# A change to a kernel

A Trainium2 kernel in raw Bass. Each change is traced through the code before it is run; then its result is given, and at the end why.

## The inputs

From the reference program:

~~~python
kernel_name = 'mk_gnn_ffn_d2_gnn_r16_3b7cc6'
~~~

The reference program's inputs, by name, type and shape:

~~~text
x: float32 [6250, 256]
src: int32 [100000]
dst: int32 [100000]
edge_type_16: int32 [100000]
edge_weight1: float32 [100000, 1]
L0_gnn_W: float32 [256, 8, 32]
L0_gnn_att_src: float32 [8, 32]
L0_gnn_att_dst: float32 [8, 32]
L0_gnn_bias: float32 [256]
L0_ffn_router_w: float32 [32, 256]
L0_ffn_router_b: float32 [32]
L0_ffn_W1: float32 [32, 256, 64]
L0_ffn_b1: float32 [32, 64]
L0_ffn_W2: float32 [32, 64, 256]
L0_ffn_b2: float32 [32, 256]
L1_gnn_weight: float32 [16, 256, 256]
L1_ffn_Wr: float32 [256, 8]
L1_ffn_br: float32 [8]
L1_ffn_W1: float32 [8, 256, 512]
L1_ffn_b1: float32 [8, 512]
L1_ffn_W2: float32 [8, 512, 256]
L1_ffn_b2: float32 [8, 256]
L1_ffn_gamma: float32 [256]
L1_ffn_beta: float32 [256]
~~~

## The kernel

This version passes the check below. Parts that the changes do not touch are left out, as marked.

~~~python
from contextlib import ExitStack, contextmanager
import concourse.bass as bass
import concourse.mybir as mybir
F32 = mybir.dt.float32
BF16 = mybir.dt.bfloat16
I32 = mybir.dt.int32
U32 = mybir.dt.uint32
ALU = mybir.AluOpType
ACT = mybir.ActivationFunctionType
AX = mybir.AxisListType.X
P = 128
N_NODES, N_EDGES, D = 6250, 100000, 256
# ... lines 13 to 18 left out
RING, AHEAD = 8, 3
RELS = 16
KD = D // P
# ... lines 22 to 39 left out
E0, H0 = 32, 64
# ... lines 41 to 46 left out
class Chain:
    def __init__(self, p, eng, sem):
        self.p, self.eng, self.sem, self.base, self.n = p, eng, sem, 0, 0
# ... lines 50 to 59 left out
    def back(self, n):
        assert self.n == n, self.n
        self.eng.sem_inc(self.sem, -n)
# ... lines 63 to 65 left out
class Program:
# ... lines 67 to 69 left out
        self.bank = [ctx.enter_context(nc.psum_tensor(f"bank{i}", [P, 512], F32)) for i in range(8)]
# ... lines 71 to 99 left out
    def alone(self, eng):
        eng.sem_inc(self.passed, 1)
    def keep(self, name, shape, dt):
        return self.ctx.enter_context(self.nc.sbuf_tensor(name, shape, dt))
    def sem(self, name):
        self.in_use.append(self.nc.alloc_semaphore(name))
        return self.in_use[-1]
# ... lines 107 to 124 left out
def search_and_project(p: Program):
    nc, a = p.nc, p.a
    RING_X = 6
# ... lines 128 to 133 left out
    with p.phase() as ctx:
# ... lines 135 to 166 left out
        wa = sb("wa", [P, KD, HROW + HEADS], F32)
# ... lines 168 to 171 left out
        xt = [sb(f"xt{u}", [P, D], F32) for u in range(RING_X)]
# ... lines 173 to 177 left out
        dst_in, w_in, att_in, edge_in = (p.sem(x) for x in ("dst_in", "w_in", "att_in", "edge_in"))
# ... lines 179 to 188 left out
        normed, turned, copied, h_psum, h_ready = (p.sem(x) for x in ("x_normed", "x_turned", "x_copied", "h_psum", "h_ready"))
# ... lines 190 to 195 left out
        def _(sp):
# ... lines 197 to 200 left out
            for k in range(KD):
                sp.dma_start(wa[:, k, 0:HROW].rearrange("p (h c) -> p h c", c=HW)[:, :, 0:HEAD_DIM],
                             a["L0_gnn_W"][k * P:(k + 1) * P]).then_inc(w_in, 16)
# ... lines 204 to 263 left out
        def _(dve):
# ... lines 265 to 278 left out
            dve.wait_ge(w_in, 16 * KD)
            for k in range(KD):
# ... lines 281 to 285 left out
            dve.sem_inc(wa_ready, 1)
# ... lines 287 to 299 left out
            def norms(lo, hi):
                for g in range(lo, hi):
                    if g >= RING_X:
                        dve.wait_ge(turned, g - RING_X + 1)
                    dve.tensor_scalar(xn[g % RING_X][:], xa[:, g, 0:D], p.ms[:, g, 0:1], p.ms[:, g, 3:4],
                                      ALU.subtract, ALU.mult).then_inc(normed, 1)
# ... lines 306 to 314 left out
            norms(0, 6)
# ... lines 316 to 318 left out
            norms(6, 12)
            inverse(1)
            chain(starts(0))
            norms(12, NEXT_AT + 1)
            starts(1).then_inc(start_ready, 1)
            norms(NEXT_AT + 1, COUNT_AT + 1)
# ... lines 325 to 334 left out
            norms(COUNT_AT + 1, ORDER_AT)
# ... lines 336 to 352 left out
            for k in range(PARTS):
# ... lines 354 to 358 left out
                norms(ORDER_AT + k, ORDER_AT + k + 1)
            norms(ORDER_AT + PARTS, NT)
            dve.wait_ge(ordered, 1)
            chain(dve.tensor_copy(p.info[:].rearrange("q f t -> q (f t)"), p.bank[4][:, 0:FIELDS * NT]))
            dve.sem_inc(info_ready, 1)
# ... lines 364 to 397 left out
        def _(pe):
# ... lines 399 to 405 left out
            def turn(g):
                pe.wait_ge(normed, g + 1)
                if g >= 2:
                    pe.wait_ge(copied, g - 1)
                for k in range(KD):
                    ins = pe.transpose(p.bank[g % 2][:, k * P:(k + 1) * P], xn[g % RING_X][:, k * P:(k + 1) * P], p.ident[:])
                ins.then_inc(turned, 1)
            def project(g):
                pe.wait_ge(copied, g + 1)
                if g >= 2:
                    pe.wait_ge(h_ready, g - 1)
                for k in range(KD):
                    ins = pe.matmul(p.bank[2 + g % 2][:, 0:HROW + HEADS], xt[g % RING_X][:, k * P:(k + 1) * P], wa[:, k, :],
                                    start=(k == 0), stop=(k == KD - 1))
# ... lines 420 to 456 left out
        def _(act):
# ... lines 458 to 462 left out
            def copy(g):
# ... lines 464 to 466 left out
                act.activation(xt[g % RING_X][:], p.bank[g % 2][:, 0:D], ACT.Copy).then_inc(copied, 1)
            def result(g):
# ... lines 469 to 472 left out
                act.activation(hrow[g % RING_X][:], ps[:, 0:HROW], ACT.Copy)
                act.activation(xa[:, g, D:REC], ps[:, HROW:HROW + HEADS], ACT.Copy).then_inc(h_ready, 1)
            root(0)
            for g in range(NT):
# ... lines 477 to 479 left out
                if g == RING_X:
                    act.wait_ge(edge_in, 48)
                    act.activation(s_pair[:, :, 1], s_wgt[:], ACT.Copy).then_inc(weight_ready, 1)
# ... lines 483 to 497 left out
def attention(p: Program):
# ... lines 499 to 501 left out
    BLOCKS = E0 * H0 // P
    BANKS = BLOCKS // 2
    PT = 2 * P
    BIG = 2.0 ** 100
    HALF = BLOCKS // 2
# ... lines 507 to 510 left out
    with p.phase() as ctx:
# ... lines 512 to 536 left out
        w1 = sb("mo_w1", [P, KD, E0 * H0], F32)
        w2 = sb("mo_w2", [P, BLOCKS, D], F32)
        b1 = sb("mo_b1", [P, BLOCKS], F32)
        b2 = sb("mo_b2", [E0, D], F32)
        rwt = sb("mo_rwt", [P, KD, E0], F32)
        rb = sb("mo_rb", [P, E0], F32)
        other = sb("mo_other", [E0, E0, H0], BF16)
        identb = sb("mo_identb", [P, P], BF16)
        stats = sb("mo_stats", [P, 2, 6], F32)
        mom = sb("mo_mom", [P, 4, 4], F32)
        stats2 = sb("mo_stats2", [P, 2, 6], F32)
        warm = sb("mo_warm", [P, 1], F32)
        xn = sb("mo_xn", [P, 2, D], F32)
        xt = sb("mo_xt", [P, KD, PT], F32)
        logits = sb("mo_logits", [P, 2, E0], F32)
        best = sb("mo_best", [P, 2, 8], F32)
        best_i = sb("mo_best_i", [P, 2, 8], U32)
        expert = sb("mo_expert", [P, 2], F32)
        hot = sb("mo_hot", [P, 2, E0], BF16)
        nots = sb("mo_nots", [E0, PT], BF16)
        ones = sb("mo_ones", [E0, PT], F32)
        ht = sb("mo_ht", [P, HALF, PT], F32)
        wr = sb("tr_wr", [P, KD, RELS * D], F32)
        xn2 = sb("tr_xn", [P, 2, D], F32)
        xt2 = sb("tr_xt", [P, KD, PT], F32)
        trow = [sb(f"tr_row{s}", [P, CW], F32) for s in range(SLOTS_T)]
        xr = sb("tr_x", [P, 2 * RING, D], F32)
        rw, b1_rows = xn[0:E0, 0, :], xn[0:BLOCKS, 1, 0:P]
        bias_in, cleared, x_taken = (p.sem(x) for x in ("gat_bias_in", "gat_cleared", "gat_x_taken"))
        idx_ready, gathered = ([p.sem(f"gat_{x}{u}") for u in range(2)] for x in ("idx_ready", "gathered"))
        summing = p.sem("gat_summing")
        scores_ready, p_ready, summed, step, setup, placed = (
# ... lines 569 to 575 stand in the diff
        x_stored, normed2, x_turned2, copied2, multiplied, evacuated, spent, wr_in, keyed = (
            p.sem(f"tr_{x}") for x in ("x_stored", "normed2", "x_turned2", "copied2", "multiplied", "evacuated", "spent",
                                       "wr_in", "keyed"))
        stored = [p.sem(f"tr_stored{s}") for s in range(SLOTS_T)]
        choosing, norming, ending = (p.sem(f"mo_{x}") for x in ("choosing", "norming", "ending"))
        block = ctx.enter_context(nc.Block())
        def items(eng, t):
            return eng.value_load(p.items[0:1, bass.ds(t, 1)], min_val=1, max_val=-(-N_EDGES // JCOL))
        def items1(eng, t):
            return eng.value_load(p.items1[0:1, bass.ds(t, 1)], min_val=1, max_val=-(-N_EDGES // COLS1[1]))
        def tail_base(eng, t):
            return eng.value_load(p.tails[0:1, bass.ds(t, 1)], min_val=0, max_val=N_EDGES)
        def column(u, j):
            return WIDTH - 1 - j if u else j
        def columns(u, lo, hi):
            return (rows[:, WIDTH - hi:WIDTH - lo, :] if u else rows[:, lo:hi, :])[:, :, 0:HROW]
        def width(g):
            return 2 if not isinstance(g, int) else 0 if not 0 <= g <= PAIRS else 1 if g == PAIRS else 2
        def slot(g):
            return g % RING if isinstance(g, int) else g & (RING - 1)
        def x_row(g, u):
            return xr[:, bass.ds(slot(g) * 2 + u, 1), :].rearrange("q o d -> q (o d)")
        def at_least(eng, sem, value):
            if not isinstance(value, int) or value > 0:
# ... lines 600 to 606 stand in the diff
            with eng.Fori(first, last) as i:
                pair(i)
        @block.sync
# ... lines 610 to 627 stand in the diff
            moved = p.x_moved.rearrange("(t q) d -> q t d", q=P)
            table = p.transformed.rearrange("(t q r) d -> t q (r d)", q=P, r=RELS)
            def store(g):
                n = width(g)
                if n:
                    sp.wait_ge(taken, g + 1)
                    sp.wait_ge(x_stored, 16 * (g + RING))
                    p.alone(sp)
                    sp.dma_start(moved[:, bass.ds(2 * g, n), :], xr[:, bass.ds(slot(g) * 2, n), :]).then_inc(x_stored, 16)
            def store_chunks(g):
                for c in range(CHUNKS_T * width(g)):
                    sp.wait_ge(evacuated, g * 2 * CHUNKS_T + c + 1)
                    p.alone(sp)
                    sp.dma_start(table[bass.ds(2 * g + c // CHUNKS_T, 1), :, c % CHUNKS_T * CW:(c % CHUNKS_T + 1) * CW]
                                 .rearrange("o q c -> (o q) c"), trow[c % SLOTS_T][:]).then_inc(stored[c % SLOTS_T], 16)
            def pair(i):
                store(i - 3)
                store_chunks(i - 4)
            in_pairs(sp, pair, 5)
            for i in range(PAIRS, PAIRS + 5):
                pair(i)
            sp.wait_ge(x_stored, 16 * (PAIRS + 1 + RING))
            for s in range(SLOTS_T):
                sp.wait_ge(stored[s], 16 * NT * CHUNKS_T // SLOTS_T)
        @block.gpsimd
        def _(pool):
# ... lines 654 to 660 left out
            def tile(i, u, t):
# ... lines 662 to 665 left out
                def gather(s):
# ... lines 667 to 678 left out
                    if s == 0:
                        pool.wait_ge(x_taken, t + 1)
# ... lines 681 to 706 left out
        def _(act):
            act.activation(rows[:, COLS1[0]:WIDTH // 2, :], p.ones[:, 0:1].unsqueeze(2).broadcast_to([P, WIDTH // 2 - COLS1[0], HT]),
                           ACT.Copy, scale=0.0).then_inc(cleared, 1)
            def exps(i, u, t):
                n = items(act, t)
                act.wait_ge(scores_ready, t + 1)
                p.alone(act)
                act.activation(columns(u, 0, WIN)[:, :, HEAD_DIM:HROW:HW], score[:, 1:, :], ACT.Exp).then_inc(p_ready, 1)
                with act.If(n > SLOTS):
                    c0 = tail_base(act, t)
                    with act.Fori(SLOTS, n) as k:
                        act.wait_ge(t_scores, c0 + k - SLOTS + 1)
                        act.activation(t_buf[:, :, HEAD_DIM:HROW:HW], t_score[:, 0:JCOL * HEADS].rearrange("q (j h) -> q j h", h=HEADS), ACT.Exp)
                        act.activation(t_fade[:], t_score[:, JCOL * HEADS:], ACT.Exp).then_inc(t_p, 1)
            def roots(i):
                lo, hi = (0 if width(i - 1) else 2), (2 + width(i - 3) if width(i - 3) else width(i - 1))
                if lo < hi:
                    act.wait_ge(varied, i)
                    p.alone(act)
                    act.activation(mom[:, lo:hi, 2], mom[:, lo:hi, 1], ACT.Sqrt, bias=p.eps[:, 0:1]).then_inc(rooted, 1)
                    act.activation(warm[:], p.eps[:], ACT.Exp)
            def turned_copy(g, turned, to, done):
                n = width(g)
                if n:
                    act.wait_ge(turned, g + 1)
                    p.alone(act)
                    act.activation(to[:, :, 0:n * P], p.bank[0][:].rearrange("q (k c) -> q k c", k=KD)[:, :, 0:n * P],
                                   ACT.Copy).then_inc(done, 1)
            def one_hot(g):
                n = width(g)
                if n:
                    at_least(act, made, g)
                    act.wait_ge(one_turned, g + 1)
                    p.alone(act)
                    act.activation(nots[:, 0:n * P], p.bank[1][0:E0, P:P + n * P], ACT.Copy, bias=-1.0)
                    act.activation(ones[:, 0:n * P], p.bank[1][0:E0, P:P + n * P], ACT.Copy).then_inc(hot_ready, 1)
            def relus(g, k):
                n = width(g)
                if n:
                    at_least(act, spent, g * BANKS + k - 3)
                    act.wait_ge(hidden, g * BANKS + k + 1)
                    p.alone(act)
                    for h in range(2):
                        b = 2 * k + h
                        ins = act.activation(ht[:, b % HALF, 0:n * P], p.bank[2 + k % 2][:, h * PT:h * PT + n * P], ACT.Relu,
                                             bias=b1[:, b:b + 1])
                    ins.then_inc(relued, 1)
            def chunk(g, c):
                if c < CHUNKS_T * width(g):
                    act.wait_ge(multiplied, g * 2 * CHUNKS_T + c + 1)
# ... lines 757 to 771 stand in the diff
                    relus(i - 2, k)
                    if EARLY_T + 1 + k < LATE_T:
                        chunk(i - 4, EARLY_T + 1 + k)
                    if k == BANKS // 2 - 1 and width(i) == 2:
                        exps(i, 1, 2 * i + 1)
                turned_copy(i - 1, x_turned, xt, copied)
                for c in range(LATE_T, 2 * CHUNKS_T):
                    chunk(i - 4, c)
                turned_copy(i - 3, x_turned2, xt2, copied2)
            in_pairs(act, pair, 5)
            for i in range(PAIRS, PAIRS + 5):
# ... lines 783 to 795 stand in the diff
                    at_least(pe, free, copies)
                    pe.wait_ge(ready, g + 1)
                    for u in range(n):
                        for k in range(KD):
                            ins = pe.transpose(p.bank[0][:, k * PT + u * P:k * PT + (u + 1) * P], x[:, u, k * P:(k + 1) * P], p.ident[:])
                    ins.then_inc(done, 1)
            def turn1(g):
                turn(g, normed, xn, copied2, g - 2, x_turned)
            def turn2(g):
                turn(g, normed2, xn2, copied, g + 3 if not isinstance(g, int) else min(g + 3, PAIRS + 1), x_turned2)
            def route(g):
                n = width(g)
                if n:
                    at_least(pe, chosen, g)
                    pe.wait_ge(copied, g + 1)
                    for u in range(n):
                        for k in range(KD):
                            ins = pe.matmul(p.bank[1][:, u * E0:(u + 1) * E0], xt[:, k, u * P:(u + 1) * P], rwt[:, k, :],
                                            start=(k == 0), stop=(k == KD - 1))
                    ins.then_inc(routed, 1)
            def one_turn(g):
                n = width(g)
                if n:
                    at_least(pe, hot_ready, g)
                    pe.wait_ge(chosen, g + 1)
                    for u in range(n):
                        ins = pe.matmul(p.bank[1][0:E0, P + u * P:P + (u + 1) * P], hot[:, u, :], identb[:], start=True, stop=True)
                    ins.then_inc(one_turned, 1)
            def into(g, k):
                n = width(g)
                if n:
                    if k == 0:
                        pe.wait_ge(hot_ready, g + 1)
                    at_least(pe, relued, g * BANKS + k - 1)
# ... lines 830 to 834 left out
                    def units(h):
                        b = 2 * k + h
                        for kd in range(KD):
                            ins = pe.matmul(to[h], w1[:, kd, b * P:(b + 1) * P], xt[:, kd, 0:n * P],
                                            start=(h == 0 and kd == 0), stop=(h == 1 and kd == KD - 1))
                        return ins
                    units(0)
                    mask(0)
                    mask(1)
                    ins = units(1)
                    ins.then_inc(hidden, 1)
            def outof(g, k):
                n = width(g)
                if n:
                    if k == 0:
                        at_least(pe, taken, g)
                    pe.wait_ge(relued, g * BANKS + k + 1)
                    for u in range(n):
                        for b in range(2 * k, 2 * k + 2):
                            ins = pe.matmul(p.bank[4 + u][:, 0:D], ht[:, b % HALF, u * P:(u + 1) * P], w2[:, b, :],
                                            start=(b == 0), stop=False)
                    ins.then_inc(spent, 1)
                    if k == BANKS - 1:
                        for u in range(n):
                            ins = pe.matmul(p.bank[4 + u][:, 0:D], ones[:, u * P:(u + 1) * P], b2[:], start=False, stop=True)
                        ins.then_inc(made, 1)
            def chunk(g, c):
                if c < CHUNKS_T * width(g):
# ... lines 863 to 868 stand in the diff
                                        start=(k == 0), stop=(k == KD - 1))
                    ins.then_inc(multiplied, 1)
            def pair(g):
                for c in range(EARLY_T):
                    chunk(g - 2, c)
                one_turn(g)
                chunk(g - 2, EARLY_T)
                for k in range(BANKS):
                    into(g, k)
                    if k >= 2:
                        outof(g, k - 2)
                    if EARLY_T + 1 + k < LATE_T:
                        chunk(g - 2, EARLY_T + 1 + k)
                    if k == BANKS // 2 - 1:
                        turn1(g + 1)
                for c in range(LATE_T, LATE_T + 1):
                    chunk(g - 2, c)
                outof(g, BANKS - 2)
                outof(g, BANKS - 1)
                for c in range(LATE_T + 1, 2 * CHUNKS_T):
                    chunk(g - 2, c)
                turn2(g - 1)
# ... lines 891 to 896 stand in the diff
        @block.vector
        def _(dve):
            chain = Chain(p, dve, setup)
            dve.memset(rows[:, WIDTH // 2:WIDTH - COLS1[0], :], 0.0).then_inc(cleared, 1)
            for u in range(2):
                dve.sem_inc(idx_ready[u], 1)
            dve.sem_inc(summed, 2)
            dve.sem_inc(x_taken, 2)
# ... lines 905 to 917 stand in the diff
            def heads(ap):
                return ap.rearrange("q (h c) -> q h c", h=HEADS)
            def choose(g):
                n = width(g)
                if not n:
                    return
                dve.wait_ge(routed, 1)
                dve.sem_inc(routed, -1)
                chain_c(dve.tensor_tensor(logits[:, 0:n, :], p.bank[1][:, 0:n * E0].rearrange("q (u e) -> q u e", e=E0),
                                          spread(rb[:], 1, [P, n, E0]), ALU.add))
                for u in range(n):
                    ins = dve.max(best[:, u, :], logits[:, u, :])
                chain_c(ins)
                for u in range(n):
                    ins = dve.max_index(best_i[:, u, :], best[:, u, :], logits[:, u, :])
                chain_c(ins)
                chain_c(dve.tensor_copy(expert[:, 0:n], best_i[:, 0:n, 0]))
                chain_c.back(CHOOSE_STEPS)
                dve.tensor_tensor(hot[:, 0:n, :], spread(expert[:, 0:n], 2, [P, n, E0]),
                                  spread(p.count[:, 0:E0], 1, [P, n, E0]), ALU.is_equal).then_inc(chosen, 1)
            def finish(g):
                n = width(g)
                if not n:
# ... lines 941 to 946 left out
                dve.sem_inc(taken, 1)
                for u in range(n):
                    ins = dve.bn_stats(stats2[:, u, :], x_row(g, u))
                chain_e(ins)
                for u in range(n):
                    ins = dve.bn_aggr(mom[:, 2 + u, 0:2], stats2[:, u, :])
                chain_e(ins)
                chain_e.back(END_STEPS)
            def norms(i):
                a, b = i - 1, i - 3
                lo, hi = (0 if width(a) else 2), (2 + width(b) if width(b) else width(a))
                if lo >= hi:
                    return
                dve.wait_ge(rooted, 1)
                dve.sem_inc(rooted, -1)
                chain_n(dve.reciprocal(mom[:, lo:hi, 3], mom[:, lo:hi, 2]))
                chain_n.back(NORM_STEPS)
                for g, m, to, ready in ((a, 0, xn, normed), (b, 2, xn2, normed2)):
                    if width(g):
                        for u in range(width(g)):
                            ins = dve.tensor_scalar(to[:, u, :], x_row(g, u), mom[:, m + u, 0:1], mom[:, m + u, 3:4],
                                                    ALU.subtract, ALU.mult)
                        ins.then_inc(ready, 1)
            def lagged(i):
# ... lines 971 to 977 stand in the diff
                degree = info(t, DEG)
                chain(dve.tensor_scalar(mask[:], place[:, u, :], degree, NEVER, ALU.is_ge, ALU.mult))
                dve.wait_ge(gathered[u], until)
                p.alone(dve)
                sc = score[:, 1:, :]
                g = columns(u, 0, WIN).rearrange("q j (h c) -> q j h c", c=HW)
                chain(dve.tensor_tensor(sc, g[:, :, :, HEAD_DIM],
                                        spread(xs[u][:, D:REC], 1, [P, WIN, HEADS]), ALU.add))
                chain(dve.scalar_tensor_tensor(sc, sc, 0.2, sc, ALU.mult, ALU.max))
                chain(dve.tensor_tensor(sc, sc, spread(mask[:], 2, [P, WIN, HEADS]), ALU.add))
                chain(dve.tensor_reduce(top[:, 0, :], score[:].rearrange("q j h -> q h j"), AX, ALU.max))
                dve.tensor_tensor(sc, sc, spread(top[:, 0, :], 1, [P, WIN, HEADS]), ALU.subtract).then_inc(scores_ready, 1)
                ranks = (rows[:, WIDTH - 1:WIDTH - 1 - WIN:-1, HROW] if u else rows[:, 0:WIN, HROW])
                chain(dve.scalar_tensor_tensor(p.win[:, bass.ds(t, 1), 0:WIN].rearrange("q o j -> q (o j)"), ranks, float(RELS), typ[u][:],
                                               ALU.mult, ALU.add))
                if i is not PAIRS:
                    chain(dve.tensor_copy(key[:], w_buf[u][:, 0::2]))
                    chain(dve.tensor_copy(p.win[:, bass.ds(t + 2, 1), WIN:].rearrange("q o j -> q (o j)"), w_buf[u][:, 1::2]))
# ... lines 996 to 1003 stand in the diff
                    return columns(u, AT[s], AT[s] + COLS[s])
                total = columns(u, 0, JCOL)
                def weigh(s):
                    m = part(s).rearrange("q j (h c) -> q j h c", c=HW)
                    dve.tensor_tensor(m[:, :, :, 0:HEAD_DIM], m[:, :, :, 0:HEAD_DIM],
                                      m[:, :, :, HEAD_DIM:HW].broadcast_to([P, COLS[s], HEADS, HEAD_DIM]), ALU.mult).then_inc(summing, 1)
                def add(s):
                    dve.wait_ge(summing, 2 * s + 1)
                    dve.tensor_tensor(total, total, columns(u, JCOL, 2 * JCOL) if s == 0 else part(s), ALU.add).then_inc(summing, 1)
                def item(s):
                    weigh(s)
                    if s >= 1:
                        add(s - 1)
                def last(s):
                    add(s)
                    dve.wait_ge(summing, 2 * s + 2)
                    dve.sem_inc(summing, -(2 * s + 2))
                in_order(dve, n, item, last)
                half = columns(u, 0, JCOL // 2)
                chain(dve.tensor_tensor(half, half, columns(u, JCOL // 2, JCOL), ALU.add))
                chain(dve.tensor_tensor(acc[:], rows[:, column(u, 0), 0:HROW], rows[:, column(u, 1), 0:HROW], ALU.add))
                dve.sem_inc(summed, 1)
                with dve.If(n > SLOTS):
# ... lines 1027 to 1030 left out
                    with dve.Fori(SLOTS, n) as k:
# ... lines 1032 to 1035 left out
                        dve.tensor_scalar(t_idx_i[:], t_key[:], RELS.bit_length() - 1, None, ALU.arith_shift_right).then_inc(t_idx, 1)
                        chain_k(dve.tensor_scalar(t_mask[:], p.count[:, 0:JCOL], t_pos[:, 1:2], NEVER, ALU.is_ge, ALU.mult))
                        dve.wait_ge(t_rows, 16 * JCOL * (c + 1))
                        ts = t_score[:, 0:JCOL * HEADS].rearrange("q (j h) -> q j h", h=HEADS)
                        tg = t_buf[:, :, 0:HROW].rearrange("q j (h c) -> q j h c", c=HW)
                        chain_k(dve.tensor_tensor(ts, tg[:, :, :, HEAD_DIM],
                                                  spread(xs[u][:, D:REC], 1, [P, JCOL, HEADS]), ALU.add))
                        chain_k(dve.scalar_tensor_tensor(ts, ts, 0.2, ts, ALU.mult, ALU.max))
                        chain_k(dve.tensor_tensor(ts, ts, spread(t_mask[:], 2, [P, JCOL, HEADS]), ALU.add))
                        chain_k(dve.tensor_reduce(t_max[:], ts.rearrange("q j h -> q h j"), AX, ALU.max))
                        chain_k(dve.tensor_tensor(top[:, 1, :], top[:, 0, :], t_max[:], ALU.max))
                        dve.tensor_tensor(ts, ts, spread(top[:, 1, :], 1, [P, JCOL, HEADS]), ALU.subtract)
                        dve.tensor_tensor(t_score[:, JCOL * HEADS:], top[:, 0, :], top[:, 1, :], ALU.subtract).then_inc(t_scores, 1)
                        dve.wait_ge(t_p, c + 1)
                        p.alone(dve)
                        chain_k(dve.tensor_copy(top[:, 0, :], top[:, 1, :]))
                        m = t_buf[:, :, 0:HROW].rearrange("q j (h c) -> q j h c", c=HW)
                        chain_k(dve.tensor_tensor(m[:, :, :, 0:HEAD_DIM], m[:, :, :, 0:HEAD_DIM],
                                                  m[:, :, :, HEAD_DIM:HW].broadcast_to([P, JCOL, HEADS, HEAD_DIM]), ALU.mult))
                        dve.tensor_reduce(t_acc[:], t_buf[:, :, 0:HROW].rearrange("q j c -> q c j"), AX, ALU.add)
                        chain_k(dve.tensor_tensor(heads(acc[:]), heads(acc[:]), spread(t_fade[:], 2, [P, HEADS, HW]), ALU.mult))
                        dve.tensor_tensor(acc[:], acc[:], t_acc[:], ALU.add).then_inc(t_done, 1)
                        dve.wait_ge(t_done, c + 1)
                        p.alone(dve)
# ... lines 1060 to 1066 stand in the diff
                chain(dve.tensor_tensor(heads(o[:]), heads(acc[:])[:, :, 0:HEAD_DIM], spread(inv[:, 1, :], 2, [P, HEADS, HEAD_DIM]), ALU.mult))
                chain(dve.tensor_tensor(o[:], o[:], bias[:], ALU.add))
                x = x_row(i, u)
                if u == 0:
                    dve.wait_ge(x_stored, 16 * (i + 1))
                    p.alone(dve)
                chain(dve.scalar_tensor_tensor(x, o[:], 0.0, xs[u][:, 0:D], ALU.max, ALU.add))
                dve.sem_inc(x_taken, 1)
                chain(dve.bn_stats(stats[:, u, :], x))
# ... lines 1076 to 1083 stand in the diff
                lagged(i)
                norms(i)
def relations(p: Program):
    nc, a = p.nc, p.a
    BUFFERS = 3
    ROUNDS = NT // BUFFERS
    assert ROUNDS * BUFFERS + 1 == NT
    with p.phase() as ctx:
        def sb(n, s, d):
            return ctx.enter_context(nc.sbuf_tensor(n, s, d))
        key_i = sb("rel_key_i", [P, NT + BUFFERS, WIN], I32)
        weight = sb("rel_weight", [P, NT, WIN], F32)
        idx = [sb(f"rel_idx{b}", [P, WIN], I32) for b in range(BUFFERS)]
        rows = [sb(f"rel_rows{b}", [P, WIN, D], F32) for b in range(BUFFERS)]
        now = sb("rel_now", [P, WIN], F32)
        until = sb("rel_until", [1, 3, NT], F32)
        until_i = sb("rel_until_i", [1, NT], I32)
        t_pos = sb("rt_pos", [P, 3], F32)
        t_at_i = sb("rt_at_i", [P, 1], I32)
        t_win = sb("rt_win", [P, 2 * WIN], F32)
        t_idx_i = sb("rt_idx_i", [P, JCOL], I32)
        t_w = sb("rt_w", [P, JCOL], F32)
        stats, moments = sb("rel_stats6", [P, 6], F32), sb("rel_moments", [P, 2], F32)
# ... lines 1107 to 1174 left out
        def _(act):
            act.activation(rows[1][:, COLS1[0]:, :].rearrange("q j (m c) -> q (j m) c", c=P),
                           spread(p.ones[:], 1, [P, (WIN - COLS1[0]) * KD, P]), ACT.Copy, scale=0.0).then_inc(used[1], 1)
            act.wait_ge(tables, 1)
            for b in range(BUFFERS):
                act.activation(idx[b][:], key_i[:, b, :], ACT.Copy).then_inc(idx_ready[b], 1)
            def tile(i, b, t):
# ... lines 1182 to 1184 left out
                act.activation(idx[b][:], key_i[:, bass.ds(t + BUFFERS, 1), :].rearrange("q o j -> q (o j)"),
                               ACT.Copy).then_inc(idx_ready[b], 1)
            in_rounds(act, tile)
        @block.vector
        def _(dve):
# ... lines 1190 to 1213 left out
            def tile(i, b, t):
# ... lines 1215 to 1224 left out
                def last(s):
                    dve.sem_inc(added, -(AT[s] + COLS[s]))
# ... lines 1227 to 1257 left out
                dve.sem_inc(used[b], 1)
# ... lines 1259 to 1263 left out
def choose_two(p: Program):
    nc, a = p.nc, p.a
    with p.phase() as ctx:
# ... lines 1267 to 1271 left out
        sums = sb("col_sums", [P, KD], F32)
        wr = sb("wr1", [P, KD, E1], F32)
# ... lines 1274 to 1276 left out
        rooted, weight_ready, means_ready, w_in, summed, mean_ready, logits_done, steps, exp_ready, exp_done, pair_ready, spread_done = (
            p.sem(f"two_{x}") for x in ("rooted", "weight_ready", "means_ready", "w_in", "summed", "mean_ready", "logits_done", "steps",
                                        "exp_ready", "exp_done", "pair_ready", "spread_done"))
        block = ctx.enter_context(nc.Block())
        logit, e, rw, s, eq, rev, s2, q = (row[:, n, :] for n in range(8))
        pair = one[:, 10:12]
        @block.sync
        def _(sp):
            sp.dma_start(wr[:], a["L1_ffn_Wr"].rearrange("(k q) e -> q k e", q=P)).then_inc(w_in, 16)
            sp.dma_start(br[:], a["L1_ffn_br"].rearrange("(o e) -> o e", o=1)).then_inc(w_in, 16)
        @block.tensor
        def _(pe):
            pe.wait_ge(weight_ready, 1)
            for t in range(NT):
                for k in range(KD):
# ... lines 1292 to 1296 left out
            pe.wait_ge(w_in, 32)
            pe.wait_ge(mean_ready, 1)
            for k in range(KD):
                ins = pe.matmul(p.bank[2][0:1, 0:E1], sums[:, k:k + 1], wr[:, k, :], start=(k == 0), stop=(k == KD - 1))
# ... lines 1301 to 1310 left out
        def _(dve):
# ... lines 1312 to 1321 left out
            for k in range(KD):
# ... lines 1323 to 1325 left out
            dve.wait_ge(w_in, 32)
# ... lines 1327 to 1335 left out
            chain(dve.tensor_scalar(rw, e, one[:, 2:3], None, ALU.mult))
            chain(dve.tensor_scalar(q, rw, CAPACITY / N_NODES, None, ALU.min))
# ... lines 1338 to 1358 left out
def feed_forward(p: Program):
    nc, a = p.nc, p.a
    G, PAIRS = 4, NT // 8
    assert PAIRS * 2 * G + 1 == NT
    F = H1 // P
    EF = 2 * F
    with p.phase() as ctx:
        def sb(n, s, d):
            return ctx.enter_context(nc.sbuf_tensor(n, s, d))
        w1 = sb("ff_w1", [P, 2, KD, H1], F32)
        w2 = sb("ff_w2", [P, EF, D], F32)
        b1_rows = sb("ff_b1_rows", [EF, P], F32)
        b1 = sb("ff_b1", [P, EF], F32)
# ... lines 1372 to 1374 left out
        xt = [sb(f"ff_xt{s}", [P, KD, G * P], F32) for s in range(2)]
# ... lines 1376 to 1381 left out
        w_in, scaled, normed, turned, copied, hidden, gelued, out_done, taken, varied, rooted, finished, steps, setup = (
            p.sem(f"ff_{x}") for x in ("w_in", "scaled", "normed", "turned", "copied", "hidden", "gelued",
# ... lines 1384 to 1390 left out
        def _(sp):
            for n in range(2):
                e = sp.value_load(p.two_i[0:1, n:n + 1], min_val=0, max_val=E1 - 1)
                sp.dma_start(w1[:, n], a["L1_ffn_W1"][bass.ds(e, 1)].rearrange("o (k q) f -> q (o k) f", q=P)).then_inc(w_in, 16)
                sp.dma_start(w2[:, n * F:(n + 1) * F], a["L1_ffn_W2"][bass.ds(e, 1)].rearrange("o (f q) d -> q (o f) d", q=P)).then_inc(w_in, 16)
                sp.dma_start(b1_rows[n * F:(n + 1) * F, :], a["L1_ffn_b1"][bass.ds(e, 1)].rearrange("o (f q) -> (o f) q", q=P)).then_inc(w_in, 16)
                sp.dma_start(b2[:, n], a["L1_ffn_b2"][bass.ds(e, 1)].broadcast_to([P, D])).then_inc(w_in, 16)
            for n, name in enumerate(("L1_ffn_gamma", "L1_ffn_beta")):
                sp.dma_start(gb[:, n], bass.AP(tensor=a[name].tensor, offset=0, ap=[[0, P], [1, D]])).then_inc(w_in, 16)
        @block.tensor
        def _(pe):
            for s in (turned, hidden, out_done):
                pe.sem_inc(s, U)
            pe.wait_ge(w_in, 16 * 10)
            pe.transpose(p.bank[6][:, 0:EF], b1_rows[:], p.ident[0:EF, 0:EF]).then_inc(b1_turned, 1)
            def into(g, slot, tiles):
                pe.wait_ge(normed, done(g))
                for j in range(tiles):
                    c = g * G + j
                    pe.wait_ge(copied, done(c - 2))
                    for k in range(KD):
                        ins = pe.transpose(p.bank[j % 2][:, k * P:(k + 1) * P], xg[slot][:, j, k * P:(k + 1) * P], p.ident[:])
                    ins.then_inc(turned, 1)
                pe.wait_ge(copied, done(g * G + (tiles - 1)))
                for ef in range(EF):
                    pe.wait_ge(gelued, done(g * EF + ef - 4))
                    for k in range(KD):
                        ins = pe.matmul(p.bank[2 + ef % 4][:, 0:tiles * P], w1[:, ef // F, k, (ef % F) * P:(ef % F + 1) * P],
                                        xt[slot][:, k, 0:tiles * P], start=(k == 0), stop=(k == KD - 1))
# ... lines 1420 to 1441 left out
        def _(act):
            for s in (copied, gelued, rooted):
                act.sem_inc(s, U)
            act.wait_ge(b1_ready, 1)
            def group(g, slot, tiles):
                for j in range(tiles):
                    act.wait_ge(turned, done(g * G + j))
                    act.activation(xt[slot][:, :, j * P:(j + 1) * P], p.bank[j % 2][:, 0:D].rearrange("q (k c) -> q k c", c=P),
                                   ACT.Copy).then_inc(copied, 1)
                act.wait_ge(out_done, done(g * G - 2 * G + (G - 1)))
                p.alone(act)
                for ef in range(EF):
                    act.wait_ge(hidden, done(g * EF + ef))
                    act.activation(gt[slot][:, ef, 0:tiles * P], p.bank[2 + ef % 4][:, 0:tiles * P], ACT.Gelu,
                                   bias=b1[:, ef:ef + 1]).then_inc(gelued, 1)
            def roots(g, n, tiles):
                act.wait_ge(varied, done(g))
                act.activation(ms[n][:, 0:tiles, 2], ms[n][:, 0:tiles, 1], ACT.Sqrt, bias=p.eps[:, 0:1]).then_inc(rooted, 1)
            group(0, 0, G)
            group(1, 1, G)
            with act.Fori(0, PAIRS - 1) as i:
                for n in range(2):
                    group(i * 2 + (n + 2), n, G)
                    roots(i * 2 + n, n, G)
            group(END, 0, 1)
            roots(END - 2, 0, G)
            roots(END - 1, 1, G)
            roots(END, 0, 1)
# ... lines 1470 to 1486 left out
        def _(dve):
            first = Chain(p, dve, setup)
            for s in (normed, taken, varied, finished):
                dve.sem_inc(s, U)
            dve.wait_ge(w_in, 16 * 10)
            dve.wait_ge(b1_turned, 1)
            dve.tensor_copy(b1[:], p.bank[6][:, 0:EF]).then_inc(b1_ready, 1)
# ... lines 1494 to 1573 left out
_INS = ["x", "src", "dst", "edge_type_16", "edge_weight1", "L0_gnn_W", "L0_gnn_att_src", "L0_gnn_att_dst", "L0_gnn_bias",
        "L0_ffn_router_w", "L0_ffn_router_b", "L0_ffn_W1", "L0_ffn_b1", "L0_ffn_W2", "L0_ffn_b2", "L1_gnn_weight",
# ... lines 1576 to 1596 left out
~~~

## The check

Each version is built for the chip and then run in the instruction-level simulator with its race detector on. The run must end, and the outputs must be finite and agree with the reference within bounds. A version can fail by a data race, a semaphore race, a deadlock, NaN or inf, wrong values, a read of memory that it has not written, or a refusal by the build. The simulator fills memory that was never written with NaN and refuses most reads of bytes that still belong to an earlier tile.

## Change 1, to the kernel above

~~~diff
--- before.py
+++ after.py
@@ -569,7 +569,8 @@
             p.sem(f"gat_{x}") for x in ("scores", "p_ready", "summed", "step", "setup", "placed"))
         t_at, t_window, t_idx, t_rows, t_scores, t_p, t_done, t_steps, t_begin = (
             p.sem(f"gat_t_{x}") for x in ("at", "window", "idx", "rows", "scores", "p", "done", "steps", "begin"))
-        w_in, set_turned, set_ready, other_ready = (p.sem(f"mo_{x}") for x in ("w_in", "set_turned", "set_ready", "other_ready"))
+        w_in, set_in, set_turned, set_ready, other_ready = (p.sem(f"mo_{x}") for x in ("w_in", "set_in", "set_turned", "set_ready", "other_ready"))
+        W_LOADS = 5
         varied, rooted, warmed, normed, x_turned, copied, routed, chosen, one_turned, hot_ready, hidden, relued, made, taken = (
             p.sem(f"mo_{x}") for x in ("varied", "rooted", "warmed", "normed", "x_turned", "copied", "routed", "chosen",
                                        "one_turned", "hot_ready", "hidden", "relued", "made", "taken"))
@@ -600,7 +601,7 @@
                 eng.wait_ge(sem, value)
         def info(t, c):
             return p.info[:, c, bass.ds(t, 1)]
-        LAG = 4
+        LAG, EAGER = 4, 3
         def in_pairs(eng, pair, first, last=PAIRS):
             for i in range(first):
                 pair(i)
@@ -610,18 +611,20 @@
         def _(sp):
             flat = a["L0_gnn_bias"]
             sp.dma_start(bias[:], bass.AP(tensor=flat.tensor, offset=0, ap=[[0, P], [1, D]])).then_inc(bias_in, 16)
-            sp.dma_start(rw[:], a["L0_ffn_router_w"]).then_inc(w_in, 16)
+            sp.dma_start(rw[:], a["L0_ffn_router_w"]).then_inc(set_in, 16)
+            sp.dma_start(b1_rows[:], a["L0_ffn_b1"].rearrange("(b e) h -> b (e h)", e=P // H0)).then_inc(set_in, 16)
             sp.dma_start(rb[:], bass.AP(tensor=a["L0_ffn_router_b"].tensor, offset=0, ap=[[0, P], [1, E0]])).then_inc(w_in, 16)
-            sp.dma_start(b1_rows[:], a["L0_ffn_b1"].rearrange("(b e) h -> b (e h)", e=P // H0)).then_inc(w_in, 16)
             sp.dma_start(b2[:], a["L0_ffn_b2"]).then_inc(w_in, 16)
             for k in range(KD):
                 sp.dma_start(w1[:, k, :].rearrange("q (e h) -> q e h", h=H0),
                              a["L0_ffn_W1"][:, k * P:(k + 1) * P, :].rearrange("e q h -> q e h")).then_inc(w_in, 16)
             sp.dma_start(w2[:], a["L0_ffn_W2"].rearrange("e h d -> (e h) d").rearrange("(b f) d -> f b d", f=P)).then_inc(w_in, 16)
+            sp.wait_ge(x_taken, 4)
             for k in range(KD):
                 sp.dma_start(wr[:, k, :].rearrange("q (r o) -> q r o", o=D),
                              a["L1_gnn_weight"][:, k * P:(k + 1) * P, :].rearrange("r q o -> q r o")).then_inc(wr_in, 16)
-            sp.wait_ge(w_in, 16 * 7)
+            sp.wait_ge(w_in, 16 * W_LOADS)
+            sp.wait_ge(set_in, 32)
             sp.wait_ge(bias_in, 16)
             sp.wait_ge(wr_in, 16 * KD)
             sp.sem_inc(x_stored, 16 * RING)
@@ -757,15 +760,38 @@
                     at_least(act, stored[c % SLOTS_T], 16 * (g * (2 * CHUNKS_T // SLOTS_T) + c // SLOTS_T))
                     p.alone(act)
                     act.activation(trow[c % SLOTS_T][:], p.bank[6 + c % 2][:], ACT.Copy).then_inc(evacuated, 1)
+            act.wait_ge(set_turned, 1)
+            act.activation(rwt[:].rearrange("q k e -> q (k e)"), p.bank[2][:, 0:KD * E0], ACT.Copy)
+            act.activation(b1[:], p.bank[3][:, 0:BLOCKS], ACT.Copy).then_inc(set_ready, 1)
             act.wait_ge(set_ready, 1)
+            def second():
+                roots(1)
+                turned_copy(0, x_turned, xt, copied)
+                exps(1, 0, 2)
+                one_hot(0)
+                exps(1, 1, 3)
+                for k in range(EAGER):
+                    relus(0, k)
+            def third():
+                roots(2)
+                exps(2, 0, 4)
+                for k in range(EAGER, BANKS):
+                    relus(0, k)
+                    if k == BANKS - 2:
+                        exps(2, 1, 5)
+                turned_copy(1, x_turned, xt, copied)
+                one_hot(1)
             def pair(i):
+                if isinstance(i, int) and i in (1, 2):
+                    return second() if i == 1 else third()
                 for c in range(2):
                     chunk(i - 4, c)
                 if width(i):
                     exps(i, 0, 2 * i)
                 for c in range(2, EARLY_T):
                     chunk(i - 4, c)
-                one_hot(i - 2)
+                if not (isinstance(i, int) and i == 3):
+                    one_hot(i - 2)
                 chunk(i - 4, EARLY_T)
                 roots(i)
                 for k in range(BANKS):
@@ -783,13 +809,12 @@
                 pair(i)
         @block.tensor
         def _(pe):
-            pe.wait_ge(w_in, 16 * 7)
+            pe.wait_ge(set_in, 32)
             for k in range(KD):
                 pe.transpose(p.bank[2][:, k * E0:(k + 1) * E0], rw[:, k * P:(k + 1) * P], p.ident[0:E0, 0:E0])
             pe.transpose(p.bank[3][:, 0:BLOCKS], b1_rows, p.ident[0:BLOCKS, 0:BLOCKS]).then_inc(set_turned, 1)
             pe.wait_ge(set_ready, 1)
             pe.wait_ge(other_ready, 1)
-            pe.wait_ge(wr_in, 16 * KD)
             def turn(g, ready, x, free, copies, done):
                 n = width(g)
                 if n:
@@ -863,6 +888,8 @@
                     u, m = c // CHUNKS_T, c % CHUNKS_T
                     if c == 0:
                         pe.wait_ge(copied2, g + 1)
+                        if isinstance(g, int) and g == 0:
+                            pe.wait_ge(wr_in, 16 * KD)
                     at_least(pe, evacuated, g * 2 * CHUNKS_T + c - 1)
                     for k in range(KD):
                         ins = pe.matmul(p.bank[6 + c % 2][:], xt2[:, k, u * P:(u + 1) * P], wr[:, k, m * CW:(m + 1) * CW],
@@ -891,6 +918,7 @@
                 route(g + 1)
             turn1(0)
             route(0)
+            pe.wait_ge(w_in, 16 * W_LOADS)
             in_pairs(pe, pair, 3, PAIRS - 1)
             for g in range(PAIRS - 1, PAIRS + 3):
                 pair(g)
@@ -905,13 +933,9 @@
             chain(dve.memset(score[:], LOWEST))
             chain(dve.tensor_copy(identb[:], p.ident[:]))
             dve.tensor_scalar(other[:], spread(p.ident[0:E0, 0:E0], 2, [E0, E0, H0]), BIG, None, ALU.mult).then_inc(other_ready, 1)
-            dve.wait_ge(set_turned, 1)
-            chain(dve.tensor_copy(rwt[:].rearrange("q k e -> q (k e)"), p.bank[2][:, 0:KD * E0]))
-            dve.tensor_copy(b1[:], p.bank[3][:, 0:BLOCKS]).then_inc(set_ready, 1)
             dve.wait_ge(cleared, 2)
             dve.wait_ge(placed, 1)
             dve.wait_ge(bias_in, 16)
-            dve.wait_ge(w_in, 16 * 7)
             chain, chain_k = Chain(p, dve, step), Chain(p, dve, t_steps)
             chain_c, chain_n, chain_e, chain_b = (Chain(p, dve, x) for x in (choosing, norming, ending, t_begin))
             STEPS, LAST_STEPS, TAIL_STEPS, CHOOSE_STEPS, NORM_STEPS, END_STEPS = 19, 15, 12, 4, 1, 3
@@ -971,7 +995,8 @@
                 finish(i - 3)
                 if width(i - 1) or width(i - 3):
                     dve.sem_inc(varied, 1)
-                choose(i - 2)
+                if not (isinstance(i, int) and i in (2, 3)):
+                    choose(i - 2)
             def tile(i, u, t):
                 n = items(dve, t)
                 until = dve.value_load(until_i[0:1, bass.ds(t, 1)], min_val=16, max_val=16 * (WIN + 2) * (PAIRS + 1))
@@ -996,8 +1021,11 @@
                     chain(dve.tensor_copy(w_at[u][:], p.place_i[:, bass.ds(t + 4, 1), :].rearrange("q o c -> q (o c)")))
                     chain(dve.tensor_scalar(typ[u][:], key[:], RELS - 1, None, ALU.bitwise_and))
                     dve.tensor_scalar(idx[u][:], key[:], RELS.bit_length() - 1, None, ALU.arith_shift_right).then_inc(idx_ready[u], 1)
-                if u == 0:
+                early = isinstance(i, int) and i in (1, 2)
+                if u == 0 and not early:
                     lagged(i)
+                if u == 1 and early and i == 2:
+                    choose(1)
                 dve.wait_ge(p_ready, 1)
                 dve.sem_inc(p_ready, -1)
                 def part(s):
@@ -1060,7 +1088,7 @@
                         chain_k(dve.tensor_scalar(t_pos[:, 0:1], t_pos[:, 0:1], float(JCOL), None, ALU.add))
                         chain_k(dve.tensor_scalar(t_pos[:, 1:2], t_pos[:, 1:2], -float(JCOL), None, ALU.add))
                         chain_k.back(TAIL_STEPS)
-                if u == 0:
+                if u == 0 and not early:
                     norms(i)
                 chain(dve.tensor_scalar(inv[:, 0, :], heads(acc[:])[:, :, HEAD_DIM], 1e-16, None, ALU.add))
                 chain(dve.reciprocal(inv[:, 1, :], inv[:, 0, :]))
@@ -1076,8 +1104,16 @@
                 chain(dve.bn_aggr(mom[:, u, 0:2], stats[:, u, :]))
                 chain.back(LAST_STEPS if i is PAIRS else STEPS)
             def pair(i):
+                if isinstance(i, int) and i in (1, 2):
+                    lagged(i)
+                    if i == 1:
+                        dve.wait_ge(set_turned, 1)
+                    norms(i)
                 for u in range(2):
                     tile(i, u, 2 * i + u)
+                    if isinstance(i, int) and i == 1 and u == 0:
+                        dve.wait_ge(w_in, 16 * W_LOADS)
+                        choose(0)
             in_pairs(dve, pair, LAG)
             tile(PAIRS, 0, 2 * PAIRS)
             for i in range(PAIRS + 1, PAIRS + 4):
~~~

### Trace

1. The hunks, in order.
 - Names: semaphore `set_in` and constant `W_LOADS = 5` are added.
 - Helpers: `EAGER = 3` stands beside `LAG = 4`.
 - SP: `rw` and `b1_rows` (views of `xn`) now count on `set_in`; `rb`, `b2`, `w1` and `w2` stay on `w_in`. `sp.wait_ge(x_taken, 4)` stands before the two `wr` loads, and the closing waits are renumbered.
 - ACT: it copies bank 2 into `rwt` and bank 3 into `b1`, and increments `set_ready`. `second()` and `third()` replace pairs 1 and 2, and `one_hot` is skipped at pair 3.
 - PE: it starts on `set_in` 32. The `wr_in` wait moves to the first `chunk` of g = 0, and the `w_in` wait moves after `route(0)`.
 - DVE: the set copies and the `w_in` wait are removed. `choose` is skipped in `lagged` at 2 and 3. `lagged` and `norms` run ahead of the tiles in pairs 1 and 2. `choose(0)` and `choose(1)` get new places.

2. Load counts. `w_in` now receives `rb` (1), `b2` (1), `w1` for k = 0, 1 (2) and `w2` (1), which makes 5 and 80 in all, equal to `16 * W_LOADS`. `set_in` receives `rw` and `b1_rows`, 32 in all, equal to both waits. The old count was 5 + 2 = 7. Each wait is on a full total, so the Trainium skill's rule on DMA semaphores (only the full count shows that all data landed) is respected. The counts close.

3. Do the set copies hold on ACT? PE transposes into banks 2 and 3, and the last transpose carries `.then_inc(set_turned, 1)`. ACT waits for 1, reads `p.bank[2][:, 0:KD * E0]` (64 columns) and `p.bank[3][:, 0:BLOCKS]` (BLOCKS = 32*64/128 = 16), and writes fp32 to SBUF. Matmul-type instructions complete in order on PE, so one increment covers both banks. PE waits `set_ready` before it goes on, and ACT waits for it too before any `relus` reads `b1`. This closes.

4. Does `norms(1)` overwrite `rw` while PE still reads it? `rw` and `b1_rows` lie in `xn`. In DVE `pair(1)`, `dve.wait_ge(set_turned, 1)` stands before `norms(i)`, and `set_turned` follows PE's reads, which follow `set_in` 32. This closes.

5. Is the SP wait on `x_taken` reachable? The initial value comes from `dve.sem_inc(x_taken, 2)`. Each tile then adds one by `dve.sem_inc(x_taken, 1)`, after x has been written. Tile t = 0 gives 3 and tile t = 1 gives 4. So SP goes past `sp.wait_ge(x_taken, 4)` only when DVE has finished that part of both tiles of pair 0.

6. What does DVE need from SP on the way to those two increments? `bias_in` 16 comes from the first SP load, before the new wait, so it is met. `cleared` 2 comes from DVE and ACT. In the tile body the lines are:
 `if u == 0: dve.wait_ge(x_stored, 16 * (i + 1))`
 and only afterwards the `scalar_tensor_tensor` into `x` and `dve.sem_inc(x_taken, 1)`. With i = 0 and u = 0 the wait is for `x_stored` >= 16.

7. Who raises `x_stored` to 16? One printed source is `sp.sem_inc(x_stored, 16 * RING)`, worth 128. It stands on SP after the `wr` loads and after the waits on `w_in`, `set_in`, `bias_in` and `wr_in`, so it is after the new `sp.wait_ge(x_taken, 4)`. The other source is the `.then_inc(x_stored, 16)` in `store(g)`, which runs in SP's `pair`, later still, and itself waits `x_stored` >= 16*(g + 8).

8. Could an unprinted line prime it? The totals answer. `store(0)` waits 128, and with 128 primed it raises the value to 144. DVE at pair 8 waits 16*9 = 144, which is exactly the store of pair 0 whose ring slot it reuses. SP's last wait is 16*(PAIRS + 1 + 8), which is 128 plus one increment per pair. A second priming would make all these waits meaningless, so the priming is the single SP line. The printed DVE preamble, from the `sem_inc(summed, 2)` line through the hunk ending at `STEPS`, has no increment of `x_stored`.

9. Hand run of the cycle. SP issues bias, `rw`, `b1_rows`, `rb`, `b2`, the `w1` loads and `w2`, then stops with `x_taken` = 2. DVE runs its preamble, enters `pair(0)`, which takes no early branch because i is 0, and goes through tile 0. If everything else arrives, it stops at `x_stored` >= 16 with `x_stored` = 0. It has not incremented `x_taken`, which stays 2. SP needs 4. Neither can move.

10. Does another path free either engine? In the printed lines `x_taken` is raised only by DVE, and the pool's `pool.wait_ge(x_taken, t + 1)` allows tiles 0 and 1 with the initial 2 and tile 2 only from 3. That fits one increment per finished tile and no extra source. In the version before the change, SP reached the priming after load completions only, with no dependency on DVE, so tile 0's wait was met. The added line turns it into a cycle.

11. Remaining places, briefly. PE reads `w1`, `w2` and `b2` in `into` and `outof` after its `w_in` wait; `turn1(0)` and `route(0)` before it need only `xt` and `rwt`, the latter through `set_ready`. DVE reads `rb` in `choose(0)` after its own `w_in` wait. PE `chunk(0, 0)` waits `wr_in` before it reads `wr`, and g = 0 is an int there, since `in_pairs(pe, pair, 3, PAIRS - 1)` unrolls pairs 0 to 2 and chunk g = 0 belongs to pair 2.

12. Choose order. `choose(0)` runs in pair 1 after tile 0, and `choose(1)` in pair 2 at u = 1. `lagged(2)` and `lagged(3)` skip those two, and `lagged(4)` takes `choose(2)`. Each index is taken once. ACT likewise runs `one_hot(0)` in `second()` and `one_hot(1)` in `third()`, skips it at 3, and takes 2 at pair 4. The relus are k = 0..2 in `second()` and 3..7 in `third()`, with BANKS = 8, so all are covered. All of this lies after tile 0 of pair 0 on DVE and is never reached there.

13. Weighing. No earlier race shows: the pre-stop work on `xn`, bank 2 and bank 3 is ordered by steps 3 and 4. The cycle between `sp.wait_ge(x_taken, 4)` and DVE's `x_stored` >= 16 does not depend on timing and is met in the first tile. The forecast is a hang, with SP and DVE waiting on each other for ever.

Verdict before the run: it deadlocks (chance of passing: 3 in 100).

### Result

The version deadlocked.

~~~text
DeadlockException: Deadlock detected!
simulate(): machine quiescent with 29 timeline(s) still parked — deadlock:
  Core 0: DVE waits for SP, SP waits for DVE.
  The program has branches, so an instruction said to be still to come may never run.
  Core 0: DVE is stuck at I-5702 (EventSemaphore, just before kernel.py:1101): tr_x_stored (Sem144) is 0 and must be >= 16. SP I-1692 (EventSemaphore, just before kernel.py:639) would add 128, but comes 3 instructions after I-1686, where SP is stuck; 7 more instructions would add to it.
  Core 0: SP is stuck at I-1686 (D
~~~

## Trying a fix

Steps 5 to 9 found this cycle. The message shows DVE at tr_x_stored 0, needing 16, with SP's 128 (`16 * RING`) still behind I-1686. The message is cut there; by the code that is `sp.wait_ge(x_taken, 4)`. The priming has to precede that wait, which stays.

~~~diff
--- before.py
+++ after.py
@@ -620,4 +620,5 @@
                              a["L0_ffn_W1"][:, k * P:(k + 1) * P, :].rearrange("e q h -> q e h")).then_inc(w_in, 16)
             sp.dma_start(w2[:], a["L0_ffn_W2"].rearrange("e h d -> (e h) d").rearrange("(b f) d -> f b d", f=P)).then_inc(w_in, 16)
+            sp.sem_inc(x_stored, 16 * RING)
             sp.wait_ge(x_taken, 4)
             for k in range(KD):
@@ -628,5 +629,4 @@
             sp.wait_ge(bias_in, 16)
             sp.wait_ge(wr_in, 16 * KD)
-            sp.sem_inc(x_stored, 16 * RING)
             moved = p.x_moved.rearrange("(t q) d -> q t d", q=P)
             table = p.transformed.rearrange("(t q r) d -> t q (r d)", q=P, r=RELS)
~~~

With 128 primed before SP stops, DVE passes its waits for 16 in pair 0 and both tiles raise `x_taken` to 4, which frees the `wr` loads. The total stays 128 plus 16 per store, and every store still follows the priming on SP. The main risk is a fault in the reordered pairs 1 and 2 that the hang hid. Their order of `choose`, `one_hot`, `relus` and `turned_copy` appears to close, so a pass is likely. Chance of passing: 86 in 100.

The patched version passed the check.

The run confirms that the moved priming frees both queues, and the reordered pairs 1 and 2 pass with it; the patched version was not run on a chip. The patch cures the fault. It keeps the delayed `wr` loads and gives up only the indirect order of DVE's first `x` write behind the weight loads. The forecast's "its waits for 16 in pair 0" is wrong: there is one wait, under `if u == 0:` in tile 0.

## Why change 1 failed

An engine runs the waits of its queue in order, and the message places SP's increment of 128 behind the instruction at which SP is stuck, so a credit queued behind a wait does not exist until that wait is met. In the kernel before the change, the printed SP lines ahead of the priming waited only for loads. The credit says that unused `xr` slots are free, which depends on no load. The Trainium skill's page on debugging hangs lists unsatisfiable semaphore waits as a cause, so a chip would be expected to hang too (not run).

The trace in hindsight. The verdict was right. Steps 7 and 9 decided it and hold. One detail of step 11 is false: it says that `turn1(0)` and `route(0)` need only `xt` and `rwt`, but `turn1(0)` reads `xn` and `p.ident`, and only `route(0)` reads `xt` and `rwt`. Neither reads a `w_in` load, so the step's conclusion stands. Step 8 inferred from totals that no left-out line primes `x_stored`; the reported 0 settles that for the moment of the hang. Step 9 assumed that the left-out gather path delivers its data; the result shows that DVE got as far as the `x_stored` wait. Steps 3, 4, 11 and 12 concern lines that the patched version keeps, and it passed in the simulator. The trace named no second fault, and the run showed none.

To carry over. When a wait is inserted into a queue, follow the awaited engine from its start to the increment and check that it needs nothing, directly or through another engine, that the delayed queue issues after the new wait, initial credits included.
